# A change to a kernel

A Trainium2 kernel in raw Bass. Each change is traced through the code before it is run; then its result is given, and at the end why.

## The inputs

From the reference program:

~~~python
kernel_name = 'mk_decoder_postln_d2_seqx_r4_229e72'
~~~

The reference program's inputs, by name, type and shape:

~~~text
x: float32 [4, 512, 256]
ctx_1024: float32 [4, 1601, 256]
fside_1xSxS2_0: float32 [1, 512, 1601]
mask_BxS2_if1: int32 [4, 1601]
L0_attn_theta_K: float32 [256, 256]
L0_attn_theta_V: float32 [256, 256]
L0_attn_theta_Q: float32 [256, 256]
L0_attn_W0: float32 [256, 256]
L0_attn_b0: float32 [256]
L0_xattn_W1: float32 [256, 256]
L0_xattn_b1: float32 [256]
L0_xattn_W2: float32 [256, 256]
L0_xattn_b2: float32 [256]
L0_ffn_Wr: float32 [256, 8]
L0_ffn_br: float32 [8]
L0_ffn_Wi: float32 [8, 256, 1024]
L0_ffn_bi: float32 [8, 1024]
L0_ffn_Wg: float32 [8, 256, 1024]
L0_ffn_bg: float32 [8, 1024]
L0_ffn_Wo: float32 [8, 1024, 256]
L0_ffn_bo: float32 [8, 256]
L0_ffn_gamma: float32 [8, 256]
L0_ffn_beta: float32 [8, 256]
L1_attn_w_qkv: float32 [768, 256]
L1_attn_w_out: float32 [256, 256]
L1_xattn_Wq: float32 [256, 256]
L1_xattn_bq: float32 [256]
L1_xattn_Wk: float32 [256, 256]
L1_xattn_bk: float32 [256]
L1_xattn_Wv: float32 [256, 256]
L1_xattn_bv: float32 [256]
L1_xattn_Wo: float32 [256, 256]
L1_xattn_bo: float32 [256]
L1_ffn_ln_gamma: float32 [256]
L1_ffn_ln_beta: float32 [256]
L1_ffn_fc1_q: int32 [256, 1024]
L1_ffn_fc1_scales: float32 [2, 1024]
L1_ffn_fc1_bias: float32 [1024]
L1_ffn_fc2_q: int32 [1024, 256]
L1_ffn_fc2_scales: float32 [8, 256]
L1_ffn_fc2_bias: float32 [256]
~~~

## The kernel

This version passes the check below. Parts that the changes do not touch are left out, as marked.

~~~python
import math
from contextlib import ExitStack
import numpy as np
import concourse.bass as bass
from concourse import mybir
P = 128
B, S, D = 4, 512, 256
T = B * S
NT = T // P
KD = D // P
TPB = S // P
S2 = 1601
NK2 = (S2 + P - 1) // P
F = 1024
NF = F // P
E = 8
# ... lines 17 to 19 left out
F16 = mybir.dt.float16
# ... lines 21 to 26 left out
class Norm:
    def __init__(self, ctx, nc, name, X, eps, side=None):
        self.nc, self.X, self.eps = nc, X, eps
        sb = lambda n, s: ctx.enter_context(nc.sbuf_tensor(f"{name}_{n}", s, F32, side=side))
        sem = lambda n: ctx.enter_context(nc.semaphore(f"{name}_{n}"))
# ... lines 32 to 45 left out
    def statistics(self, dve, c, sum_ready, first=0, per=1):
        for t in range(c * TPB, (c + 1) * TPB):
            dve.wait_ge(sum_ready, first + t // per + 1)
# ... lines 49 to 57 left out
    def inverse_deviation(self, pool, c, tiles=None):
        first, end = tiles or (c * TPB, (c + 1) * TPB)
        g = slice(first, end)
        pool.wait_ge(self.mv_ready, end)
# ... lines 62 to 72 left out
    def normalize_of(self, dve, t):
        self.nc.vector.tensor_scalar(self.X[:, t, :], self.X[:, t, :], self.mv[:, t, 0:1], self.rstd[:, t:t + 1],
                                     ALU.subtract, ALU.mult).then_inc(self.normed, 1)
    def normalize(self, dve, c, out=None):
        out = self.X if out is None else out
        dve.wait_ge(self.rstd_ready, c + 1)
        for t in range(c * TPB, (c + 1) * TPB):
            self.nc.vector.tensor_scalar(out[:, t, :], self.X[:, t, :], self.mv[:, t, 0:1], self.rstd[:, t:t + 1],
                                         ALU.subtract, ALU.mult).then_inc(self.normed, 1)
    def finish(self, dve, sum_ready, first=0, out=None):
# ... lines 83 to 87 left out
def spin(nc, bank, ident, x, n):
    for _ in range(n):
        nc.tensor.matmul(bank, ident, x, start=True, stop=True)
# ... lines 91 to 98 left out
def copy_turned(nc, act, dst, banks, c, turned, copied):
    for h in range(KD):
        act.wait_ge(turned, KD * c + h + 1)
        nc.scalar.activation(dst[:, h, c * S:(c + 1) * S], banks[h][:], ACT.Copy).then_inc(copied, 1)
# ... lines 103 to 108 stand in the diff
    thKT, thQT, thVT = (sb(n, [P, KD, D]) for n in ("thKT", "thQT", "thVT"))
# ... lines 110 to 116 stand in the diff
    GQ = sb("GQ", [P, B * TPB * (TPB + 1) // 2 * P])
    YI = sb("YI", [P, B, S])
    XY = sb("XY", [P, B, 2, TPB * HB])
# ... lines 120 to 125 stand in the diff
    norm = Norm(ctx, nc, "A_norm", X, LN_EPS)
    loaded, small_loaded, x_loaded = sem("loaded"), sem("small_loaded"), sem("x_loaded")
# ... lines 128 to 133 stand in the diff
    acc_ready, rhs_ready, u_ready, u_copied = sem("acc_ready"), sem("rhs_ready"), sem("u_ready"), sem("u_copied")
    out_ready, sum_ready, xb_ready = sem("out_ready"), sem("sum_ready"), sem("xb_ready")
    turned, copied = sem("turned"), sem("copied")
# ... lines 137 to 143 stand in the diff
        order.append((mine, 1 + sum(1 for m, _ in order if m == mine)))
    def wait_copied(eng, n):
        mine, count = order[n]
        eng.wait_ge(act_copied if mine else dve_copied, count)
    last_proj = max(n for n, (k, _) in enumerate(plain) if k in ("KT", "QT"))
# ... lines 149 to 151 left out
    blocks = [(b, i) for i in range(TPB) for b in range(B)]
    def diagonal(b, rows, columns):
        v = GN[:, b * ROW:b * ROW + TPB * (S + P)].rearrange("p (j c) -> p j c", c=S + P)
        return v[halves[rows], :, halves[columns]]
# ... lines 156 to 161 left out
    def full(b, rows, columns):
        return YI[:, b, :].rearrange("p (j c) -> p j c", c=P)[halves[rows], :, halves[columns]]
    with nc.Block() as block:
        @block.sync
# ... lines 166 to 175 stand in the diff
                sp.dma_start(t[:], rows(n)).then_inc(start_loaded, 16)
            sp.dma_start(ident[:], dram["identity"]).then_inc(loaded, 16)
            sp.dma_start(b0[:], dram["L0_attn_b0"].partition_broadcast(P)).then_inc(small_loaded, 16)
            sp.dma_start(masks[:], dram["ttt_masks"]).then_inc(small_loaded, 16)
            sp.dma_start(X[:], dram["x"].rearrange("(t p) d -> p t d", p=P)).then_inc(x_loaded, 16)
            sp.wait_ge(product, last_proj + 1)
            early.sync(sp)
            sp.wait_ge(product, len(plain))
            early.sync_pieces(sp, xcx_ready, len(steps))
        @block.tensor
        def _(pe):
            mm = nc.tensor.matmul
            for n, (kind, w) in enumerate(plain):
# ... lines 189 to 216 stand in the diff
            def masked_product(n):
                m, b = steps[n]
                cx = view(banks[n % 2][:, 0:TPB * HB])
# ... lines 220 to 227 left out
                for j in range(TPB):
                    if n < small_steps:
                        for h, r in enumerate(halves):
# ... lines 231 to 236 left out
            def both_sides(n):
                m, b = steps[n]
                out = banks[2 + b][:].rearrange("p (i j c) -> p i j c", i=2, c=HB)
                product, transposed = view(P1[:, n % 4, :]), view(XY[:, b, 1, :])
# ... lines 241 to 251 left out
                if n in EARLY_AT:
                    early.tensor(pe, banks[6:8], EARLY_AT.index(n))
# ... lines 254 to 260 left out
            def places_of(n):
                b, i = blocks[n]
                return b, i, slice(b * S + i * P, b * S + (i + 1) * P)
            def known(n):
                b, i, tok = places_of(n)
# ... lines 266 to 273 stand in the diff
                    last = mm(acc[:, 0:D], GN[:, b * ROW + j * S + i * P:b * ROW + j * S + (i + 1) * P],
                              U[:, b * TPB + j, :], start=False, stop=(j == i - 1))
                last.then_inc(acc_ready, 1)
            def output(n):
                b, i, tok = places_of(n)
                if n < 2:
                    pe.wait_ge(inverse_ready, n + 3)
# ... lines 281 to 287 stand in the diff
            def solve(n):
                b, i, _ = places_of(n)
# ... lines 290 to 294 left out
                mm(banks[2 + n % 2][:, 0:D], YI[:, b, i * P:(i + 1) * P], R[:, n % 2, :], start=True, stop=True).then_inc(u_ready, 1)
            def output_own(n):
                b, i, _ = places_of(n)
                pe.wait_ge(u_copied, n + 1)
                mm(banks[4 + n % 2][:, 0:D], GQ[:, to_queries(b, i, i):to_queries(b, i, i) + P],
# ... lines 300 to 302 left out
            for n, (b, i) in enumerate(blocks):
# ... lines 304 to 312 left out
            for c in range(B - 2, B):
                turn_group(nc, pe, X, ident[:], banks[6:8], c, norm.normed, copied, turned)
# ... lines 315 to 335 stand in the diff
                act.wait_ge(cleared, 1)
                act.wait_ge(inv_ready, small_steps - B + b + 1)
                for h, r in enumerate(halves):
                    nc.scalar.activation(full(b, h, h), view(XY[:, b, 1, :])[r], ACT.Copy).then_inc(blocks_placed, 1)
            for n, (m, b) in enumerate(steps):
# ... lines 341 to 344 left out
                nc.scalar.activation(P1[r, n % 4, :], banks[n % 2][r, 0:TPB * HB], ACT.Copy).then_inc(cx_copied, 1)
                if n > small_steps:
                    place_blocks(b - 1)
                if n - 1 in EARLY_AT:
                    early.scalar(act, banks[6:8], EARLY_AT.index(n - 1))
            place_blocks(B - 1)
            for n, (b, i) in enumerate(blocks):
                act.wait_ge(u_ready, n + 1)
                nc.scalar.activation(U[:, b * TPB + i, :], banks[2 + n % 2][:, 0:D], ACT.Copy).then_inc(u_copied, 1)
# ... lines 354 to 356 left out
            for c in range(B - 2, B):
                copy_turned(nc, act, XT, banks[6:8], c, turned, copied)
# ... lines 359 to 366 stand in the diff
                for q, m in enumerate((LEVELS - 1, 0)):
                    x = view(XY[:, b, q, :])
                    tt(x, view(G64[:, b, :]), four(m), ALU.mult).then_inc(start_tmp, 1)
                    pool.wait_ge(start_tmp, 2 * b + q + 1)
                    tt(x, x, four(LEVELS), ALU.add).then_inc(start_ready, 1)
            for b in range(B - 1):
                start(b)
            for n in range(small_steps):
# ... lines 375 to 379 left out
                tt(view(CT[:, n % 4, :]), view(G64[:, b, :]), four(m), ALU.mult).then_inc(mask_ready, 1)
                if n in PIECES_AT:
                    early.piece(pool, *divmod(PIECES_AT.index(n), 3))
# ... lines 383 to 388 left out
                    early.scale_bias(pool)
            for c in range(2, B):
# ... lines 391 to 396 stand in the diff
                if (kind, w) == ("M1", 0):
                    dve.wait_ge(start_loaded, 64)
                    dve.wait_ge(small_loaded, 32)
                    dve.wait_ge(x_loaded, 16)
                dve.wait_ge(product, n + 1)
# ... lines 402 to 418 stand in the diff
                    nc.vector.tensor_tensor(X[:, t, :], X[:, t, :], b0[:], ALU.add).then_inc(xb_ready, 1)
                    if ("GK", w) in CONTEXT_AT:
                        early.context_low(dve, CONTEXT_AT.index(("GK", w)))
                if kind == "GQ" and w[1] == TPB - 1:
                    b = w[0]
                    wait_copied(dve, n - 1)
                    for h, r in enumerate(halves):
                        nc.vector.tensor_copy(view(G64[:, b, :])[r], diagonal(b, h, h)).then_inc(packed, 1)
            for n, (m, b) in enumerate(steps):
                bank = banks[2 + b]
                if n < small_steps:
                    dve.wait_ge(xcx_ready, n + 1)
                    both = XY[:, b].rearrange("p i c -> p (i c)")
                    nc.vector.tensor_tensor(both, both, bank[:], ALU.add).then_inc(inv_ready, 1)
# ... lines 433 to 435 left out
                nc.vector.tensor_copy(full(b, 0, 1), view(bank[:, TPB * HB:])[halves[0]]).then_inc(inverse_ready, 1)
# ... lines 437 to 449 left out
            def right_side(n):
# ... lines 451 to 453 left out
                nc.vector.tensor_tensor(R[:, n % 2, :], banks[n % 2][:, 0:D], b0[:], ALU.add).then_inc(rhs_ready, 1)
# ... lines 455 to 480 left out
W_SCALE = 16.0
# ... lines 482 to 512 left out
    last = S2 // KEY_CHUNK - 1
    return c * KEY_CHUNK, S2 - last * KEY_CHUNK if c == last else KEY_CHUNK
class Early:
    def __init__(self, ctx, nc, dram):
        self.nc, self.dram = nc, dram
        sb = lambda n, s, dt=F32: ctx.enter_context(nc.sbuf_tensor(f"early_{n}", s, dt))
        sem = lambda n: ctx.enter_context(nc.semaphore(f"early_{n}"))
        self.G, self.g = sb("G", [P, KD, D]), sb("g", [P, KD])
        self.ctxT, self.bias, self.more = sb("ctxT", [P, 2, S2]), sb("bias", [P, S2]), sb("more", [P, 2, S2])
# ... lines 522 to 525 left out
        self.product, self.copied, self.bias_scaled = sem("product"), sem("copied"), sem("bias_scaled")
# ... lines 527 to 532 left out
    def sync(self, sp):
# ... lines 534 to 540 left out
        sp.dma_start(self.bias[:], dram["fside"][0:P]).then_inc(self.bias_loaded, 16)
# ... lines 542 to 561 left out
    def tensor(self, pe, banks, kind):
# ... lines 563 to 566 left out
        for h in range(2):
# ... lines 568 to 571 left out
            last.then_inc(self.product, 1)
    def scalar(self, act, banks, kind):
        a = self.nc.scalar.activation
        q = Q_SCALE * float(D) ** -0.5
        for h in range(2):
            act.wait_ge(self.product, 2 * kind + h + 1)
# ... lines 578 to 586 left out
    def context_high(self, act, k):
        act.wait_ge(self.ctx_loaded, 16 * KD)
        self.nc.scalar.activation(self.T_parts[:, 0, k, :], self.ctxT[:, k, :], ACT.Copy, scale=C_SCALE).then_inc(self.T_high, 1)
    def context_low(self, dve, k):
        dve.wait_ge(self.T_high, k + 1)
        self.nc.vector.scalar_tensor_tensor(self.T_parts[:, 1, k, :], self.ctxT[:, k, :], C_SCALE, self.T_parts[:, 0, k, :],
                                            ALU.mult, ALU.subtract).then_inc(self.T_low, 1)
# ... lines 594 to 599 left out
    def queries_high(self, act, banks):
        for m in range(KD):
            act.wait_ge(self.asked, m + 1)
            self.nc.scalar.activation(self.q_parts[:, 0, m, :], banks[m][:], ACT.Identity, bias=self.g[:, m:m + 1]).then_inc(self.q_high, 1)
    def queries_low(self, dve, banks):
        for m in range(KD):
            dve.wait_ge(self.q_high, m + 1)
            self.nc.vector.scalar_tensor_tensor(self.q_parts[:, 1, m, :], banks[m][:], self.g[:, m:m + 1], self.q_parts[:, 0, m, :],
                                                ALU.add, ALU.subtract).then_inc(self.q_low, 1)
    def scale_bias(self, pool):
        pool.wait_ge(self.bias_loaded, 16)
        self.nc.gpsimd.tensor_scalar(self.bias[:], self.bias[:], S_SCALE, 0.0, ALU.mult, ALU.add).then_inc(self.bias_scaled, 1)
    def piece(self, pool, n, step):
# ... lines 613 to 621 left out
        else:
            pool.wait_ge(self.high, n + 1)
            g.tensor_tensor(self.parts[:, 1, :], self.w, self.parts[:, 0, :], ALU.subtract).then_inc(self.low, 1)
class Route:
    def __init__(self, ctx, nc, dram, XT):
        self.nc, self.dram, self.XT = nc, dram, XT
        sb = lambda n, s, dt=F32: ctx.enter_context(nc.sbuf_tensor(f"route_{n}", s, dt, side="right"))
        sem = lambda n: ctx.enter_context(nc.semaphore(f"route_{n}"))
# ... lines 630 to 639 left out
    def tensor(self, pe, c, out, tiles=range(TPB)):
        if c == 0:
            pe.wait_ge(self.loaded, 48)
        for t in tiles:
            at = (c * TPB + t) * P
# ... lines 645 to 647 left out
    def vector(self, dve, c, out, nth=None, first=0, end=TPB):
        v, u, nth, tiles = self.nc.vector, c % 2, c if nth is None else nth, range(first, end)
        dve.wait_ge(self.routed, nth + 1)
        v.tensor_tensor(self.logits[:, u, first:end], out[:, first * E:end * E].rearrange("p (t e) -> p t e", e=E),
                        self.br[:].rearrange("p (a e) -> p a e", a=1).broadcast_to([P, end - first, E]), ALU.add).then_inc(self.logits_ready, 1)
# ... lines 653 to 665 left out
        self.first = len(self.jobs)
# ... lines 667 to 679 left out
        self.index = {job: j for j, job in enumerate(self.jobs)}
# ... lines 681 to 687 left out
def phase_cross0(nc, ctx, dram, X, XT, ident, early, route):
    sb = lambda n, s, dt=F32: ctx.enter_context(nc.sbuf_tensor(f"B_{n}", s, dt))
    sem = lambda n: ctx.enter_context(nc.semaphore(f"B_{n}"))
# ... lines 691 to 693 left out
    bias = sb("bias", [P, TPB - 1, S2])
# ... lines 695 to 701 left out
    ring = [ctx.enter_context(nc.psum_tensor(f"B_ring{i}", [P, S], F32)) for i in range(3)]
# ... lines 703 to 729 left out
        return sum(kind in "qp" for kind, _, _ in uses[:r])
    def highs(r):
        return sum(kind in "qpx" for kind, _, _ in uses[:r])
# ... lines 733 to 749 left out
        _, b, i = job
# ... lines 751 to 757 left out
    with nc.Block() as block:
# ... lines 759 to 806 left out
        def _(pe):
            mm = nc.tensor.matmul
# ... lines 809 to 838 left out
            def turn_probs(n, g):
                r = use[("p", n, g)]
                ring_free(r)
                for q, kt in enumerate(groups[g]):
                    rows = key_rows(kt)
# ... lines 844 to 853 left out
            def attend(n):
# ... lines 855 to 862 left out
                for kt in range(NK2):
                    rows = key_rows(kt)
# ... lines 865 to 909 left out
        def prob_group(n, g, a):
            k0, k1 = groups[g][0], groups[g][-1] + 1
            r = key_rows(k1 - 1) if k1 - k0 == 1 else P
            bank = ring[use[("p", n, g)] % 3]
# ... lines 914 to 1101 left out
class Carried:
    def __init__(self, ctx, nc, dram):
        self.dram = dram
        self.y_rows = nc.dram_tensor("y_rows", (PAIRS * P + COLS * P, D), F32, kind="Internal").ap()
# ... lines 1106 to 1108 left out
        sb = lambda n, s, dt=F32: ctx.enter_context(nc.sbuf_tensor(f"carried_{n}", s, dt, side="right"))
# ... lines 1110 to 1118 left out
def phase_moe(nc, ctx, held, dram, X, XT, ident, gathered, carried, route):
    sb = lambda n, s, dt=F32: ctx.enter_context(nc.sbuf_tensor(f"C_{n}", s, dt))
    ps = lambda n, s: ctx.enter_context(nc.psum_tensor(f"C_{n}", s, F32))
    sem = lambda n: held.enter_context(nc.semaphore(f"C_{n}"))
# ... lines 1123 to 1129 left out
    bias = sb("bias", [P, E, 2 * NF])
# ... lines 1131 to 1133 left out
    upto, before = sb("upto", [P, E * NT]), sb("before", [P, E * NT])
# ... lines 1135 to 1138 left out
    at, at_k = sb("at", [P, E, NT]), sb("at_k", [P, 2, E, NT])
# ... lines 1140 to 1154 left out
    R = sb("R", [P, 2, 2, D])
# ... lines 1156 to 1161 left out
    xT_ps = ps("xT", [P, KD, SLOTS])
# ... lines 1163 to 1181 left out
    with nc.Block(no_gpsimd_drain=True) as block:
# ... lines 1183 to 1202 left out
        def _(pe):
            mm = nc.tensor.matmul
# ... lines 1205 to 1227 left out
            def first(s, j):
# ... lines 1229 to 1255 left out
            for s in range(TILES + 1):
                at = round_x_after(s)
# ... lines 1258 to 1272 left out
        def _(act):
# ... lines 1274 to 1283 left out
            def gates(s, j):
# ... lines 1285 to 1291 left out
                nc.scalar.activation(gelu[:, pair % 2, i, 0:w], y_ps[n % Y_BANKS][:, 0, 0:w], ACT.Gelu, bias=b_cols[:, u, j:j + 1],
                                     scale=1.0 / W_SCALE).then_inc(gelu_ready, 1)
                nc.scalar.activation(gate[:, pair % 2, i, 0:w], y_ps[n % Y_BANKS][:, 1, 0:w], ACT.Tanh, bias=b_cols[:, u, NF + j:NF + j + 1],
                                     scale=0.5 / W_SCALE).then_inc(gate_ready, 1)
# ... lines 1296 to 1366 left out
        def _(dve):
# ... lines 1368 to 1502 left out
            def scale(s, q):
# ... lines 1504 to 1538 left out
STACK = 3 * DH
# ... lines 1540 to 1546 left out
HALF = P // 2
GROUPS = UNITS // STRIPS
SPLIT_SLOTS = 4
class HeadPlaces:
# ... lines 1551 to 1554 left out
        self.R = STACK + extra
        sb = lambda n, s, dt=F32: ctx.enter_context(nc.sbuf_tensor(f"{name}_{n}", s, dt))
# ... lines 1557 to 1565 left out
    def load_consts(self, sp):
        k_const, q_const = self.consts
        for a in range(2):
            at = a * HALF + STACK + (0 if self.causal else 1)
# ... lines 1570 to 1573 left out
        for sem, count in self.stored:
# ... lines 1575 to 1583 left out
class Heads:
    def __init__(self, ctx, nc, name, n_keys, places, V, ATT, idents, tri, ahead, behind, order, start=None):
        self.nc, self.n_keys, self.causal, self.start = nc, n_keys, places.causal, start
        self.places, self.KS, self.QS, self.slots, self.R = places, places.KS, places.QS, places.slots, places.R
# ... lines 1588 to 1603 left out
        sb = lambda n, s, dt=F32: ctx.enter_context(nc.sbuf_tensor(f"{name}_{n}", s, dt))
        ps = lambda n, s, dt=F32: ctx.enter_context(nc.psum_tensor(f"{name}_{n}", s, dt))
        sem = lambda n: ctx.enter_context(nc.semaphore(f"{name}_{n}"))
# ... lines 1607 to 1628 left out
        s, m, v, rows, token = 0, self.n_max + self.ahead, -self.behind, 1, 0
# ... lines 1630 to 1681 left out
        last = max(k for k in range(self.n_scores) if k % self.ring == i)
# ... lines 1683 to 1688 left out
    def load_rows(self, sp, g):
# ... lines 1690 to 1692 left out
        for a in range(2):
            at = a * HALF + self.R
# ... lines 1695 to 1702 left out
    def maxima_of(self, pe, n, m):
# ... lines 1704 to 1709 left out
        bank, k0 = self.max_ps[n % 2], c * (self.cw - 1)
# ... lines 1711 to 1735 left out
    def scores_of(self, pe, s):
        g, first, w = self.op_parts(s)
# ... lines 1738 to 1742 left out
        for i in range(first, first + w):
            (kt, r), u = self.tiles[i // STRIPS], i % STRIPS
            p, a = divmod(u, 2)
            rows = slice(a * HALF, a * HALF + self.R + 2)
# ... lines 1747 to 1750 left out
    def bias_scores(self, pe, s):
        g, first, w = self.op_parts(s)
# ... lines 1753 to 1774 left out
        for kind, k in self.walk():
# ... lines 1776 to 1805 left out
        before = self.tiles_before(g, i + w - 1)
# ... lines 1807 to 1811 left out
        self.nc.scalar.activation(dst, src, ACT.Exp, scale=1.0 / SCORE).then_inc(self.exp_done, 1)
    def scalar(self, act):
        for kind, k in self.walk():
# ... lines 1815 to 1853 left out
        for kind, k in self.walk():
# ... lines 1855 to 1864 left out
    def __init__(self, ctx, nc, name, X, XT, ATT, ident, WoT, bias, side=None):
        self.nc, self.X, self.XT, self.ATT, self.ident, self.WoT, self.bias, self.name = nc, X, XT, ATT, ident, WoT, bias, name
        sem = lambda n: ctx.enter_context(nc.semaphore(f"{name}_{n}"))
        sb = lambda n, shape: ctx.enter_context(nc.sbuf_tensor(f"{name}_{n}", shape, F32, side=side))
# ... lines 1869 to 1962 left out
        sem = lambda n: ctx.enter_context(nc.semaphore(f"W_{n}"))
# ... lines 1964 to 2003 left out
        sb = lambda n, s, dt=F32: ctx.enter_context(nc.sbuf_tensor(f"F_{n}", s, dt, side="right"))
        sem = lambda n: ctx.enter_context(nc.semaphore(f"F_{n}"))
        self.nc, self.dram, self.X, self.XT, self.ATT, self.ident, self.weights = nc, dram, X, XT, ATT, ident, weights
        self.after = OutProjection(ctx, nc, "Eo", X, XT, ATT, ident, dram["cross_WoT"], (dram["bo"], dram["bv"]), "right")
# ... lines 2008 to 2013 left out
        self.after.turn_ps = [banks[0][:, h, :] for h in range(KD)]
        self.after.out_ps = [banks[1][:, i, :].rearrange("p (q d) -> p q d", d=D) for i in range(2)]
# ... lines 2016 to 2056 left out
        v, after = self.nc.vector, self.after
# ... lines 2058 to 2092 left out
        after, norm_in = self.after, self.norm_in
# ... lines 2094 to 2134 left out
def phase_self(nc, ctx, dram, X, XT, ident, ATT, carried, loaded):
    qd, kd = (nc.dram_tensor(f"D_{n}", (3, UNITS, DH, S), F16, kind="Internal").ap() for n in ("qd", "kd"))
# ... lines 2137 to 2142 left out
    with ExitStack() as own:
        sb = lambda n, s, dt=F32: own.enter_context(nc.sbuf_tensor(f"D_{n}", s, dt))
        sem = lambda n: own.enter_context(nc.semaphore(f"D_{n}"))
# ... lines 2146 to 2150 left out
        banks = [own.enter_context(nc.psum_tensor(f"D_bank{i}", [P, S], F32)) for i in range(SPLIT_SLOTS)]
# ... lines 2152 to 2157 left out
        product, high_ready, low_ready = (sems(n, SPLIT_SLOTS) for n in ("product", "high_ready", "low_ready"))
# ... lines 2159 to 2163 left out
        with nc.Block(no_gpsimd_drain=True) as block:
            @block.sync
            def _(sp):
# ... lines 2167 to 2170 left out
                for b in range(1, B):
                    for k in range(2):
                        rows = carried.y_rows[(k * NT + b * TPB) * P:(k * NT + (b + 1) * TPB) * P]
# ... lines 2174 to 2183 left out
            def _(pe):
                mm = nc.tensor.matmul
# ... lines 2186 to 2215 left out
            def _(act):
# ... lines 2217 to 2221 left out
                def copy_value(b, n):
                    t = b * TPB + n
                    act.wait_ge(v_product, t + 1)
                    nc.scalar.activation(V[:, n, b * H * VW:(b + 1) * H * VW].rearrange("p (h v) -> p h v", v=VW)[:, :, 0:DH],
                                         v_ps[t % 2][:].rearrange("p (h d) -> p h d", d=DH), ACT.Copy,
                                         scale=1.0 / W_SCALE).then_inc(v_copied, 1)
# ... lines 2228 to 2251 left out
            def _(dve):
# ... lines 2253 to 2267 left out
                def rest_x(b):
                    for h in range(KD):
                        at = slice(b * S, (b + 1) * S)
# ... lines 2271 to 2303 left out
def phase_cross1(nc, ctx, last, dram, X, XT, ident, ATT, weight_parts, loaded, weights_moved):
    qd = nc.dram_tensor("E_qd", (2 * 3, UNITS, DH // 2, S), F16, kind="Internal").ap()
    kd = nc.dram_tensor("E_kd", (2 * 3, UNITS, DH // 2, S2), F16, kind="Internal").ap()
# ... lines 2307 to 2327 left out
    with ExitStack() as own:
        sb = lambda n, s, dt=F32: own.enter_context(nc.sbuf_tensor(f"E_{n}", s, dt))
        sem = lambda n: own.enter_context(nc.semaphore(f"E_{n}"))
# ... lines 2331 to 2342 left out
        after = OutProjection(own, nc, "Do", X, XT, ATT, ident, dram["self_WoT"], None)
# ... lines 2344 to 2349 left out
        product, rotated, summed, kept, high_ready, low_ready = (sem(n) for n in ("product", "rotated", "summed", "kept", "high_ready", "low_ready"))
# ... lines 2351 to 2361 left out
        def first_sync(sp):
            def load_context(n):
# ... lines 2364 to 2366 left out
                at = slice(2 * KD * c0, 2 * KD * (c0 + w))
# ... lines 2368 to 2387 left out
            def store(p):
# ... lines 2389 to 2393 left out
                dst, first, last = (qd, slice(2, 6), slice(0, 2)) if n is None else (kd, slice(0, 4), slice(4, 6))
# ... lines 2395 to 2406 left out
        def first_tensor(pe):
            mm = nc.tensor.matmul
# ... lines 2409 to 2421 left out
            def key(n):
                pe.wait_ge(ctx_loaded[n % RING], 16 * (n // RING + 1))
                project(key_at[n])
                for i in ops_of[n]:
# ... lines 2426 to 2430 left out
                    for q, kt in enumerate(kts):
                        r, at = key_rows(kt), kt * P
# ... lines 2433 to 2495 left out
        def first_gpsimd(pool):
            tt = nc.gpsimd.tensor_tensor
# ... lines 2498 to 2524 left out
        def first_vector(dve):
# ... lines 2526 to 2535 left out
            for n in range(ITEMS):
                b, kn, c0, w = part_of(n)
                bias = bq if kn is None else bk
# ... lines 2539 to 2612 left out
def phase_last(nc, ctx, dram, X, XT, ident, ATT, weight_parts, out, start):
    sb = lambda n, s, dt=F32: ctx.enter_context(nc.sbuf_tensor(f"F_{n}", s, dt))
    ps = lambda n, s: ctx.enter_context(nc.psum_tensor(f"F_{n}", s, F32))
    sem = lambda n: ctx.enter_context(nc.semaphore(f"F_{n}"))
# ... lines 2617 to 2620 left out
    after, norm_in, gamma, beta, HT, HT_parts = start.after, start.norm_in, start.gamma, start.beta, start.HT, start.HT_parts
# ... lines 2622 to 2631 left out
    with nc.Block() as block:
# ... lines 2633 to 2643 left out
        def _(pe):
            mm = nc.tensor.matmul
# ... lines 2646 to 2693 left out
        def _(act):
            def turn(c):
                for h in range(KD):
# ... lines 2697 to 2699 left out
                    nc.scalar.activation(HT[:, c % 2, h, :], turn_ps[h][:], ACT.Identity,
                                         bias=beta[:, h:h + 1], scale=gamma[:, h:h + 1]).then_inc(copied, 1)
                act.wait_ge(copied, KD * (c + 1))
                nc.scalar.copy(HT_parts[:, c, 0], HT[:, c % 2]).then_inc(ht_high, 1)
            def sigmoid(n):
# ... lines 2705 to 2707 left out
                nc.scalar.activation(sig[:, n % 2, :], y1_ps[n % 2][:], ACT.Sigmoid, bias=b1[:, n % NF:n % NF + 1]).then_inc(sig_ready, 1)
# ... lines 2709 to 2730 left out
        def _(pool):
            tt = nc.gpsimd.tensor_tensor
            def low(n):
                c, j = divmod(n, NF)
                pool.wait_ge(hidden_high, n + 1)
                tt(hidden_parts[:, c % 2, 1, j, :], hidden[:, n % 4, :], hidden_parts[:, c % 2, 0, j, :], ALU.subtract).then_inc(hidden_low, 1)
# ... lines 2737 to 2810 left out
            norm_out.normalize(dve, B - 1)
def lay_out(a, columns):
    x = a["x"].reshape(T, D)
# ... lines 2814 to 2820 stand in the diff
    self_q_rows = stacks([(block == t) * SCORE for t in range(CAUSAL)], S, 4)
    self_k_rows = stacks([(block > t) * -10000.0 for t in range(CAUSAL)] + [np.full(S, SCORE)] * 2, S, 4)
    cross_q_rows, cross_k_rows = stacks([np.full(S, MASK)], S, 3), stacks([np.full(S2, SCORE)] * 2, S2, 3)
    pairs = np.concatenate([np.arange(0, D, 2), np.arange(1, D, 2)])
    inv_freq = (1.0 / 10000.0 ** (np.arange(0, DH, 2, dtype=np.float32) / np.float32(DH))).astype(np.float32)
    angle = (np.arange(S2, dtype=np.float32)[None, :] * np.concatenate([inv_freq, inv_freq])[:, None]).astype(np.float64)
    even, odd = np.tile(angle[0::2], (H, 1)), np.tile(angle[1::2], (H, 1))
    rotary = (np.stack([np.cos(even), -np.sin(even), np.cos(odd), np.sin(odd)], axis=1) / E_SCALE).astype(np.float32)
    slots = np.arange(COLS)[None, :] * P + np.arange(P)[:, None]
    parts = {"steps": np.concatenate([np.arange(STEPS) * SLOTS, np.arange(STEPS) * SLOTS + P]),
             "tiles": np.concatenate([np.arange(WIDE), np.arange(NARROW)]),
             "part": np.arange(P)[:, None], "spare": PAIRS * P + slots}
    moe_table = np.concatenate([np.broadcast_to(parts[n], (P, w.stop - w.start)) for n, w in TABLE.items()], axis=1).astype(np.float32)
    moe_lists = np.tile(np.concatenate([np.repeat(np.arange(P), GROUP), np.repeat(np.arange(COLS), GROUP), np.arange(PAIRS) + 1]), (P, 1)).astype(np.float16)
    moe_prefix = np.stack([i < j, np.ones((P, P), bool)], axis=1).astype(np.float16)
    laid = {
# ... lines 2837 to 2841 left out
        "moe_lanes": np.tile(np.arange(E), (P, 1)).astype(np.float32), "moe_table": moe_table, "moe_lists": moe_lists, "moe_prefix": moe_prefix,
# ... lines 2843 to 2845 left out
        "expert_tail": np.tile(np.stack([a["L0_ffn_bo"], a["L0_ffn_gamma"], a["L0_ffn_beta"]], axis=1), (P, 1, 1, 1)),
# ... lines 2847 to 2875 left out
        XT = ctx.enter_context(nc.sbuf_tensor("XT", [P, KD, T], F32))
# ... lines 2877 to 2927 left out
~~~

## The check

Each version is built for the chip and then run in the instruction-level simulator with its race detector on. The run must end, and the outputs must be finite and agree with the reference within bounds. A version can fail by a data race, a semaphore race, a deadlock, NaN or inf, wrong values, a read of memory that it has not written, or a refusal by the build. The simulator fills memory that was never written with NaN and refuses most reads of bytes that still belong to an earlier tile.

## Change 1, to the kernel above

~~~diff
--- before.py
+++ after.py
@@ -103,6 +103,8 @@
 LEVELS = 7
 HB = P // 2
 ETA = 0.01 * 2.0 / D
+T_SCALE = 16.0
+G_SCALE = T_SCALE * T_SCALE
 def phase_ttt(nc, ctx, dram, X, XT, ident, early):
     sb = lambda n, s, dt=F32: ctx.enter_context(nc.sbuf_tensor(f"A_{n}", s, dt))
     sem = lambda n: ctx.enter_context(nc.semaphore(f"A_{n}"))
@@ -110,7 +112,7 @@
     thK, thQ, W0T = (sb(n, [P, KD, D]) for n in ("thK", "thQ", "W0T"))
     b0 = sb("b0", [P, D])
     masks = sb("masks", [P, (LEVELS + 1) * HB + P])
-    M1, M2 = sb("M1", [P, KD, D]), sb("M2", [P, KD, D])
+    M_parts = sb("M_parts", [P, 2, 2, KD, D], F16)
     KT, QT = sb("KT", [P, KD, T]), sb("QT", [P, KD, T])
     ROW = TPB * S
     GN = sb("GN", [P, B * ROW + S])
@@ -120,6 +122,13 @@
     early_flat = early.more[:].rearrange("p s w -> p (s w)")
     G64, CT, P1 = (early_flat[:, i * 4 * TPB * HB:(i + 1) * 4 * TPB * HB].rearrange("p (b c) -> p b c", b=4) for i in range(3))
     R = sb("R", [P, 2, D])
+    M1 = R
+    tokens = GN[:, 0:KD * T].rearrange("p (k t) -> p k t", k=KD)
+    thetas = [GN[:, KD * T + i * KD * D:KD * T + (i + 1) * KD * D] for i in range(2)]
+    def token_half(a, k, b, first=0, end=S):
+        return XT[:, k, b * S:(b + 1) * S].bitcast(F16)[:, a * S + first:a * S + end]
+    def theta_half(i, a):
+        return (thKT, thQT)[i][:].rearrange("p k d -> p (k d)").bitcast(F16)[:, a * KD * D:(a + 1) * KD * D]
     U = KT[:, :, :].rearrange("p k t -> p (k t)").rearrange("p (n d) -> p n d", d=D)
     banks = [ctx.enter_context(nc.psum_tensor(f"A_bank{i}", [P, S], F32)) for i in range(8)]
     early.places(thKT[:], thQT[:], sb("small", [P, 3 * KD])[:], thK[:], QT[:])
@@ -128,6 +137,8 @@
     proj_loaded, start_loaded, xT_loaded = [sem(f"proj_loaded{i}") for i in range(2)], sem("start_loaded"), [sem(f"xT_loaded{b}") for b in range(B)]
     product, act_copied, dve_copied = sem("product"), sem("act_copied"), sem("dve_copied")
     packed, cleared = sem("packed"), sem("cleared")
+    token_high, token_low, theta_high, theta_low = sem("token_high"), sem("token_low"), sem("theta_high"), sem("theta_low")
+    both_high, m2_high, m1_high, m1_low = sem("both_high"), sem("m2_high"), sem("m1_high"), sem("m1_low")
     mask_ready, start_tmp, start_ready = sem("mask_ready"), sem("start_tmp"), sem("start_ready")
     cx_ready, cx_copied = sem("cx_ready"), sem("cx_copied")
     xcx_ready, inv_ready, inverse_ready, blocks_placed = sem("xcx_ready"), sem("inv_ready"), sem("inverse_ready"), sem("blocks_placed")
@@ -137,7 +148,12 @@
     plain = [(w, (h, b)) for b in range(B) for w in ("KT", "QT") for h in range(KD)]
     plain += [("M2", h) for h in range(KD)] + [("M1", h) for h in range(KD)]
     plain += [(w, (b, j)) for b in range(B) for j in range(TPB) for w in ("GK", "GQ")]
-    by_act = {"M2", "KT", "GK"}
+    by_act = {"GK"}
+    PRODUCTS = ((0, 0), (0, 1), (1, 0))
+    projected = [n for n, (k, _) in enumerate(plain) if k in ("KT", "QT")]
+    parts_of = {"KT": KT, "QT": QT}
+    def half_of(kind, k, a, first, end):
+        return parts_of[kind][:, k, :].bitcast(F16)[:, a * T + first:a * T + end]
     order = []
     for kind, _ in plain:
         mine = kind in by_act
@@ -166,10 +182,10 @@
         def _(sp):
             rows = lambda n: dram[n].rearrange("(k p) d -> p k d", p=P)
             def load_tokens(b):
-                sp.dma_start(XT[:, :, b * S:(b + 1) * S], rows("xT")[:, :, b * S:(b + 1) * S]).then_inc(xT_loaded[b], 16)
-            sp.dma_start(thKT[:], rows("thKT")).then_inc(proj_loaded[0], 16)
+                sp.dma_start(tokens[:, :, b * S:(b + 1) * S], rows("xT")[:, :, b * S:(b + 1) * S]).then_inc(xT_loaded[b], 16)
+            sp.dma_start(thetas[0].rearrange("p (k d) -> p k d", d=D), rows("thKT")).then_inc(proj_loaded[0], 16)
             load_tokens(0)
-            sp.dma_start(thQT[:], rows("thQT")).then_inc(proj_loaded[1], 16)
+            sp.dma_start(thetas[1].rearrange("p (k d) -> p k d", d=D), rows("thQT")).then_inc(proj_loaded[1], 16)
             for b in range(1, B):
                 load_tokens(b)
             for t, n in ((thQ, "L0_attn_theta_Q"), (thK, "L0_attn_theta_K"), (W0T, "W0T"), (thVT, "thVT")):
@@ -189,28 +205,30 @@
                 bank = banks[n % 8]
                 if n >= 8:
                     wait_copied(pe, n - 8)
-                if kind in ("KT", "QT") and w[0] == 0:
-                    if w[1] == 0:
-                        pe.wait_ge(proj_loaded[0 if kind == "KT" else 1], 16)
-                    pe.wait_ge(xT_loaded[w[1]], 16)
+                if kind in ("KT", "QT") and w[0] == 0 and w[1] == 0:
+                    pe.wait_ge(theta_low, 1 if kind == "KT" else 2)
                 if (kind, w) == ("M2", 0):
                     pe.wait_ge(start_loaded, 64)
                 if kind in ("GK", "GQ") and w == (0, 0) and kind == "GK":
                     wait_copied(pe, last_proj)
-                    wait_copied(pe, last_proj - 1)
                 for k in range(KD):
                     if kind in ("M1", "M2"):
-                        lhsT, rhs, o = (thK if kind == "M1" else thQ)[:, k, w * P:(w + 1) * P], W0T[:, k, :], bank[:, 0:D]
-                    elif kind in ("KT", "QT"):
-                        h, b = w
-                        lhsT, rhs, o = (thKT if kind == "KT" else thQT)[:, k, h * P:(h + 1) * P], XT[:, k, b * S:(b + 1) * S], bank[:]
-                    else:
-                        b, j = w
-                        at = b * S + j * P
-                        lhsT = KT[:, k, at:at + P]
-                        rhs = (KT if kind == "GK" else QT)[:, k, at:(b + 1) * S]
-                        o = bank[:, j * P:S]
-                    last = mm(o, lhsT, rhs, start=(k == 0), stop=(k == KD - 1))
+                        last = mm(bank[:, 0:D], (thK if kind == "M1" else thQ)[:, k, w * P:(w + 1) * P], W0T[:, k, :],
+                                  start=(k == 0), stop=(k == KD - 1))
+                        continue
+                    if kind == "KT" and w[0] == 0:
+                        pe.wait_ge(token_low, KD * w[1] + k + 1)
+                    for i, (x, y) in enumerate(PRODUCTS):
+                        if kind in ("KT", "QT"):
+                            h, b = w
+                            lhsT = theta_half(0 if kind == "KT" else 1, x)[:, k * D + h * P:k * D + (h + 1) * P]
+                            rhs, o = token_half(y, k, b), bank[:]
+                        else:
+                            b, j = w
+                            at = b * S + j * P
+                            lhsT = half_of("KT", k, x, at, at + P)
+                            rhs, o = half_of("KT" if kind == "GK" else "QT", k, y, at, (b + 1) * S), bank[:, j * P:S]
+                        last = mm(o, lhsT, rhs, start=(k == 0 and i == 0), stop=(k == KD - 1 and i == 2))
                 last.then_inc(product, 1)
             for n in range(len(plain) - 8, len(plain)):
                 wait_copied(pe, n)
@@ -266,8 +284,12 @@
                 acc = banks[n % 2]
                 if n >= 2:
                     pe.wait_ge(rhs_ready, n - 1)
+                if n == 0:
+                    pe.wait_ge(m1_low, KD)
                 for k in range(KD):
-                    last = mm(acc[:, 0:D], XT[:, k, tok], M1[:, k, :], start=(k == 0), stop=(i == 0 and k == KD - 1))
+                    for q, (x, y) in enumerate(PRODUCTS):
+                        last = mm(acc[:, 0:D], token_half(x, k, b, i * P, (i + 1) * P), M_parts[:, 0, y, k, :], start=(k == 0 and q == 0),
+                                  stop=(i == 0 and k == KD - 1 and q == 2))
                 if i > 0:
                     pe.wait_ge(u_copied, (i - 1) * B + b + 1)
                 for j in range(i):
@@ -281,7 +303,8 @@
                 else:
                     pe.wait_ge(sum_ready, n - 1)
                 for k in range(KD):
-                    mm(banks[4 + n % 2][:, 0:D], XT[:, k, tok], M2[:, k, :], start=(k == 0), stop=False)
+                    for q, (x, y) in enumerate(PRODUCTS):
+                        mm(banks[4 + n % 2][:, 0:D], token_half(x, k, b, i * P, (i + 1) * P), M_parts[:, 1, y, k, :], start=(k == 0 and q == 0), stop=False)
                 for j in range(i):
                     mm(banks[4 + n % 2][:, 0:D], GQ[:, to_queries(b, j, i):to_queries(b, j, i) + P],
                        U[:, b * TPB + j, :], start=False, stop=False)
@@ -315,21 +338,41 @@
             spin(nc, banks[2][:], ident[:], XT[:, 0, 0:S], 1)
         @block.scalar
         def _(act):
+            def tokens_high(b):
+                act.wait_ge(xT_loaded[b], 16)
+                for k in range(KD):
+                    nc.scalar.activation(token_half(0, k, b), tokens[:, k, b * S:(b + 1) * S], ACT.Copy).then_inc(token_high, 1)
+            def thetas_high(i):
+                act.wait_ge(proj_loaded[i], 16)
+                nc.scalar.activation(theta_half(i, 0), thetas[i], ACT.Copy,
+                                     scale=T_SCALE).then_inc(theta_high, 1)
+            thetas_high(0)
+            tokens_high(0)
+            thetas_high(1)
+            tokens_high(1)
             for n, (kind, w) in enumerate(plain):
+                bank = banks[n % 8]
+                if kind in ("KT", "QT"):
+                    h, b = w
+                    act.wait_ge(product, n + 1)
+                    nc.scalar.activation(half_of(kind, h, 0, b * S, (b + 1) * S), bank[:], ACT.Copy).then_inc(both_high, 1)
+                    if (kind, h) == ("KT", 0) and 1 <= b < B - 1:
+                        tokens_high(b + 1)
+                    continue
+                if kind == "M2":
+                    act.wait_ge(product, n + 1)
+                    nc.scalar.activation(M_parts[:, 1, 0, w, :], bank[:, 0:D], ACT.Copy).then_inc(m2_high, 1)
+                    continue
+                if kind == "M1":
+                    wait_copied(act, n)
+                    nc.scalar.activation(M_parts[:, 0, 0, w, :], M1[:, w, :], ACT.Copy).then_inc(m1_high, 1)
+                    continue
                 if kind not in by_act:
                     continue
                 act.wait_ge(product, n + 1)
-                bank = banks[n % 8]
-                if kind == "M2":
-                    o = nc.scalar.activation(M2[:, w, :], bank[:, 0:D], ACT.Copy)
-                elif kind == "KT":
-                    h, b = w
-                    o = nc.scalar.activation(KT[:, h, b * S:(b + 1) * S], bank[:], ACT.Copy)
-                else:
-                    b, j = w
-                    o = nc.scalar.activation(GN[:, b * ROW + j * (S + P):b * ROW + (j + 1) * S], bank[:, j * P:S],
-                                             ACT.Copy, bias=-ETA, scale=-ETA)
-                o.then_inc(act_copied, 1)
+                b, j = w
+                nc.scalar.activation(GN[:, b * ROW + j * (S + P):b * ROW + (j + 1) * S], bank[:, j * P:S],
+                                     ACT.Copy, bias=-ETA, scale=-ETA / G_SCALE).then_inc(act_copied, 1)
                 if (kind, w) in CONTEXT_AT:
                     early.context_high(act, CONTEXT_AT.index((kind, w)))
             def place_blocks(b):
@@ -359,8 +402,15 @@
         @block.gpsimd
         def _(pool):
             norm.setup(pool)
+            tt = nc.gpsimd.tensor_tensor
+            for b in range(1, B):
+                for k in range(KD):
+                    pool.wait_ge(token_high, KD * b + k + 1)
+                    tt(token_half(1, k, b), tokens[:, k, b * S:(b + 1) * S], token_half(0, k, b), ALU.subtract).then_inc(token_low, 1)
+            for h in range(KD):
+                pool.wait_ge(m1_high, h + 1)
+                tt(M_parts[:, 0, 1, h, :], M1[:, h, :], M_parts[:, 0, 0, h, :], ALU.subtract).then_inc(m1_low, 1)
             pool.wait_ge(small_loaded, 32)
-            tt = nc.gpsimd.tensor_tensor
             nc.gpsimd.memset(YI[:].rearrange("p b s -> p (b s)"), 0.0).then_inc(cleared, 1)
             def start(b):
                 pool.wait_ge(packed, 2 * (b + 1))
@@ -391,6 +441,14 @@
                 norm.inverse_deviation(pool, c)
         @block.vector
         def _(dve):
+            def thetas_low(i):
+                dve.wait_ge(theta_high, i + 1)
+                nc.vector.scalar_tensor_tensor(theta_half(i, 1), thetas[i], T_SCALE, theta_half(i, 0), ALU.mult, ALU.subtract).then_inc(theta_low, 1)
+            thetas_low(0)
+            for k in range(KD):
+                dve.wait_ge(token_high, k + 1)
+                nc.vector.tensor_tensor(token_half(1, k, 0), tokens[:, k, 0:S], token_half(0, k, 0), ALU.subtract).then_inc(token_low, 1)
+            thetas_low(1)
             for n, (kind, w) in enumerate(plain):
                 if kind in by_act:
                     continue
@@ -402,17 +460,22 @@
                 bank = banks[n % 8]
                 if kind == "M1":
                     o = nc.vector.tensor_tensor(M1[:, w, :], bank[:, 0:D], thVT[:, w, :], ALU.subtract)
-                elif kind == "QT":
+                elif kind == "M2":
+                    dve.wait_ge(m2_high, w + 1)
+                    o = nc.vector.tensor_tensor(M_parts[:, 1, 1, w, :], bank[:, 0:D], M_parts[:, 1, 0, w, :], ALU.subtract)
+                elif kind in ("KT", "QT"):
                     h, b = w
-                    o = nc.vector.tensor_copy(QT[:, h, b * S:(b + 1) * S], bank[:])
+                    at = (b * S, (b + 1) * S)
+                    dve.wait_ge(both_high, projected.index(n) + 1)
+                    o = nc.vector.tensor_tensor(half_of(kind, h, 1, *at), bank[:], half_of(kind, h, 0, *at), ALU.subtract)
                 else:
                     b, j = w
                     at = to_queries(b, j, j)
-                    o = nc.vector.scalar_tensor_tensor(GQ[:, at:at + P], bank[:, j * P:(j + 1) * P], 1.0,
+                    o = nc.vector.scalar_tensor_tensor(GQ[:, at:at + P], bank[:, j * P:(j + 1) * P], G_SCALE,
                                                        masks[:, (LEVELS + 1) * HB:], ALU.add, ALU.mult)
                     if j < TPB - 1:
                         o = nc.vector.tensor_scalar(GQ[:, at + P:at + S - j * P], bank[:, (j + 1) * P:S],
-                                                    1.0, -ETA, ALU.add, ALU.mult)
+                                                    G_SCALE, -ETA / G_SCALE, ALU.add, ALU.mult)
                 o.then_inc(dve_copied, 1)
                 if kind == "GQ":
                     t = w[0] * TPB + w[1]
@@ -2814,7 +2877,7 @@
     i, j = np.meshgrid(np.arange(P), np.arange(P))
     quadrant = [((i >> m + 1) == (j >> m + 1)) & ((i >> m) % 2 == 1) & ((j >> m) % 2 == 0) for m in range(LEVELS - 1)]
     blocks = [np.tile(x[0:HB, 0:HB], (2, 1)) for x in quadrant + [quadrant[0].T, i == j]]
-    ttt_masks = np.concatenate([q.astype(np.float32) for q in blocks] + [np.where(j <= i, -ETA, 0.0).astype(np.float32)], axis=1)
+    ttt_masks = np.concatenate([q.astype(np.float32) for q in blocks] + [np.where(j <= i, -ETA / G_SCALE, 0.0).astype(np.float32)], axis=1)
     causal_tri = np.where(np.stack([i > j, j > i], axis=1), -10000.0, 0.0).astype(np.float16)
     block = np.arange(S) // P
     stacks = lambda rows, n, slots: np.repeat(np.array(rows, np.float16).reshape(-1, 1, n), 2 * slots, axis=1)
~~~

### Trace

1. The diff, hunk by hunk.
- Constants: `T_SCALE = 16.0`, `G_SCALE = 256`.
- SBUF: `M1`, `M2` leave and fp16 `M_parts` [P,2,2,KD,D] comes.
- Aliases: `M1 = R`; `tokens` and `thetas` stage in `GN`; `token_half` lies in `XT`, `theta_half` in `thKT`/`thQT`.
- Semaphores: `token_high/low`, `theta_high/low`, `both_high`, `m2_high`, `m1_high/low`.
- `by_act` shrinks to GK; `PRODUCTS`, `projected`, `half_of` are added.
- SP: the xT and theta loads go to `GN`.
- PE: KT, QT, GK, GQ, and the token products of `known` and `output`, become three fp16 products each. New waits are on `theta_low`, `token_low`, `m1_low`.
- ACT: high halves; GK scale `-ETA / G_SCALE`.
- Pool: token lows for b = 1..3, M1 lows.
- DVE: theta lows, token lows for b = 0, low halves of KT, QT, M2; GQ rescaled.
- Host: the `-ETA` block of `ttt_masks` scaled by 1/G_SCALE.

2. Space. The removed M1 and M2 take 2·2·256·4 = 4096 bytes per partition; `M_parts` takes 2·2·2·256·2 = 4096. No growth.

3. Staging in `GN`. Its width is 4·2048+512 = 8704 words. `tokens` takes 0..4095 and `thetas` 4096..5119, inside the tensor. The first printed overwrite is GK on ACT at `GN[:, b * ROW + ...]`. Does it hit bytes still being read? GK (0,0) waits `product` of its own matmul, which PE issues after the KT waits on `token_low` up to KD·3+1+1 = 8 and `theta_low` 2. Eight is the total of all token-low increments (2 from DVE, 6 from Pool), so every token reader is finished. Closed by the last KT wait.

4. Halves in place. `XT[:, k, b*S:(b+1)*S].bitcast(F16)` has 1024 elements; a = 0 takes 0..511, a = 1 takes 512..1023. `half_of` uses 2T = 4096 elements per k: high at 0, low at T. `theta_half` has 1024 elements, halves of 512. All are disjoint and in bounds. `U` overwrites KT only after `u_ready`, past all GK products. SP's `early.sync` waits `product` 16 before it can reuse thKT/thQT; PE waited on the lows before those products.

5. `M1 = R`. DVE writes M1[:, w, :], ACT reads it after `wait_copied(act, n)`, Pool after `m1_high`. The first write of R in `right_side` takes the accumulator bank of `known(0)`, where PE has `pe.wait_ge(m1_low, KD)`. Pool's reads are done by then, and Pool waited for ACT's.

6. Banks and counts. For KT/QT, ACT reads the bank and raises `both_high`; DVE waits `projected.index(n) + 1`, reads the same bank and raises `dve_copied`. The two readers are ordered, and PE's `wait_copied(pe, n - 8)` sits behind the later one. M2 has the same form through `m2_high`. M1 banks are read by DVE alone. `order` is computed from the new `by_act`, so counts follow: KT, QT, M2, M1, GQ on DVE, GK on ACT. `last_proj` is a DVE entry, so one wait covers all 16 projections; dropping `last_proj - 1` is harmless, since DVE is in order.

7. Operands. Pool's fp32 minus fp16 into fp16 has the same dtypes as `hidden_parts` in the kernel and touches only SBUF. DVE's new ops have at most one PSUM input, as the Trainium skill's PSUM page requires, and write SBUF.

8. Values. K and Q carry 16, G carries 256. GK gives -ETA·g/256 - ETA; GQ gives (g+256)·(-ETA/256); the mask carries -ETA/256. Each equals the old -ETA·(1+G). The tokens and M1, M2 are unscaled, as `known` and `output` need. The dropped low·low product is tiny.

9. Progress. ACT issues thetas 0, tokens 0, thetas 1, tokens 1, then for n = 0.. waits products. KT(0,1) triggers `tokens_high(2)`, KT(0,2) triggers `tokens_high(3)`; PE needs `token_low` of batch 2 only at n = 8, after n = 4. `m1_high` comes from ACT after DVE's M1, and DVE needs nothing from Pool there in the printed lines. No cycle.

10. `theta_low` has one incrementer, DVE, and `both_high`, `token_high`, `m1_high`, `m2_high` only ACT, `m1_low` only Pool. `token_low` has two. DVE: `token_half(1, k, 0) ... .then_inc(token_low, 1)` for k = 0, 1. Pool: `token_half(1, k, b) ... .then_inc(token_low, 1)` for b = 1, 2, 3.

11. PE waits in steps: `pe.wait_ge(token_low, KD * w[1] + k + 1)`. At n = 0, b = 0, k = 0 it waits for 1, and k = 1 for 2, and both mean DVE's pieces. Can Pool's first increment arrive before DVE's? Pool b = 1, k = 0 waits `token_high` 3. ACT reaches 3 after `tokens_high(0)`, `thetas_high(1)` and the first op of `tokens_high(1)`, gated only by `xT_loaded`, `proj_loaded` and its own queue. ACT waits for nothing from DVE on that path.

12. DVE, meanwhile, must run `thetas_low(0)` and then the two subtractions. PE's `theta_low` 1 proves only the first of these. So a legal order is: ACT raises `token_high` to 3 and 4; DVE has finished `thetas_low(0)` but neither subtraction; Pool raises `token_low` to 1 and 2. PE then passes both waits and reads `token_half(1, k, 0)`, unwritten by DVE. Could `norm.setup(pool)` close this? Its body is left out, but it is Pool setup ahead of the loop, and no printed line has Pool wait on `token_low` or on a DVE op there. The Trainium skill's overview says engines run in parallel and synchronize only through semaphores, so nothing orders the two.

13. Under likely timing DVE is first, since tokens 1 wait for later DMAs and two more ACT ops, so finite values would probably come out right. The ambiguity is still static: waits 1 and 2 can be met by different increments. A data race on the XT low half is its consequence, but the unordered increment itself is met first.

14. Weighing: space, aliases, banks, scales and progress all close. The remaining fault is `token_low`, shared by DVE and Pool while PE waits on intermediate values, and no printed edge orders Pool's first increments behind DVE's. The forecast is a failure as a semaphore race, with a data race on the same halves as the less likely name.

Verdict before the run: it fails with a semaphore race (chance of passing: 9 in 100).

### Result

The version failed with a semaphore race.

~~~text
SemaphoreRace: Pool (I-1752) increments semaphore 165:A_token_low from 2 to 3 and is not ordered after PE (I-108)'s wait for it >= 1, which can be met by DVE (I-1911) (incremented it to 1) and also by this update: on hardware the wait may pass after either.
~~~

## Trying a fix

Step 12 found this: Pool's increment of A_token_low from 2 to 3 is unordered against PE's wait for >= 1, meant for DVE's increment to 1. Pool must start behind both DVE increments; one wait there supplies that without another semaphore.

~~~diff
--- before.py
+++ after.py
@@ -404,4 +404,5 @@
             norm.setup(pool)
             tt = nc.gpsimd.tensor_tensor
+            pool.wait_ge(token_low, KD)
             for b in range(1, B):
                 for k in range(KD):
~~~

Before Pool's first increment only DVE can raise `token_low` to KD = 2, so counts 1 and 2 belong to DVE and 3 to 8 to Pool, in queue order. DVE's two subtractions need only ACT and loads, so the wait adds no cycle in the printed lines. No space or count changes. The remaining risk is a second fault in the many new aliases, above all under left-out lines. Chance of passing: 85 in 100.

The patched version passed the check.

The run confirms that the added wait ends the reported race and causes no deadlock in the simulator; the patched version was not run on a chip. The patch cures the fault: Pool's first increment now follows the two from DVE. It gives up the overlap of Pool's first batch-1 subtraction with DVE's batch-0 ones. The "must" in "Pool must start behind both DVE increments" is too strict: Pool's first increment could instead be ordered after PE's waits for 1 and 2, and a separate semaphore for Pool would also do.

## Why change 1 failed

For a wait for at least a count, where every increment adds 1 as here, an increment that it did not count has to be ordered after the wait, or after the increments that it counted. The message shows the first order missing, and the patch supplies the second. Before the change each batch of `xT` had its own `xT_loaded[b]`, so no other increment could meet that wait.

A chip could be harmed: the Trainium skill's overview says engines are ordered only by semaphores, so if Pool came first PE could read low halves in `XT` that DVE had not written. That order was not run.

The trace in hindsight. The forecast was right. Steps 10 to 12 decided it and hold. The message's step from 2 to 3 fits step 13's guess that DVE is likely to be first, but it shows that order in the simulator only.

Step 3's total of eight increments holds, and it still holds in the patched version, where the two engines go on sharing `token_low`; the total protects the later overwrite of `GN`, but not the intermediate waits.

Step 12 rested partly on the left-out body of `norm.setup`; the message settles that it supplies no ordering.

To carry over. When a change splits a stage's work between two engines that increment one semaphore by 1, check each intermediate wait value: unless the second engine's first increment is ordered after the waits meant for the first, or after the increments those waits count, add that order or give each engine its own semaphore.
